# A change to a kernel

A Trainium2 kernel in Tile for eight cores. Each change is traced through the code before it is run; then its result is given, and at the end why.

## The inputs

From the reference program:

~~~python
kernel_name = 'mk_adj_resnorm_d4_adj_r2_913527'
~~~

The reference program's inputs, by name, type and shape, before any split over the cores:

~~~text
x: bfloat16 [128, 128, 128]
adj: bfloat16 [128, 128, 128]
L0_gnn_W_q: bfloat16 [128, 128]
L0_gnn_W_k: bfloat16 [128, 128]
L0_gnn_W_v: bfloat16 [128, 128]
L0_gnn_W_e: bfloat16 [8, 1]
L0_gnn_W_o: bfloat16 [128, 128]
L1_gnn_w_se: bfloat16 [3, 128]
L1_gnn_b_se: bfloat16 [3]
L1_gnn_conv1_w: bfloat16 [128, 128, 1]
L1_gnn_bn1_g: bfloat16 [128]
L1_gnn_bn1_b: bfloat16 [128]
L1_gnn_bn1_m: bfloat16 [128]
L1_gnn_bn1_v: bfloat16 [128]
L1_gnn_conv2_w: bfloat16 [128, 128, 17]
L1_gnn_bn2_g: bfloat16 [128]
L1_gnn_bn2_b: bfloat16 [128]
L1_gnn_bn2_m: bfloat16 [128]
L1_gnn_bn2_v: bfloat16 [128]
L1_gnn_w_msg: bfloat16 [128, 128]
L1_gnn_b_msg: bfloat16 [128]
L1_gnn_w_ih: bfloat16 [384, 256]
L1_gnn_b_ih: bfloat16 [384]
L1_gnn_w_hh: bfloat16 [384, 128]
L1_gnn_b_hh: bfloat16 [384]
L2_gnn_W_w: bfloat16 [128, 128]
L2_gnn_W_b: bfloat16 [128]
L2_gnn_a_w: bfloat16 [256]
L2_gnn_a_b: bfloat16 [1]
L3_gnn_W: bfloat16 [128, 128]
L3_gnn_a: bfloat16 [4, 64]
~~~

## The kernel

This version passes the check below. Lines that stand in the diff are not repeated here, as marked.

~~~python
from concourse import mybir
import concourse.bass as bass
BF = mybir.dt.bfloat16
F32 = mybir.dt.float32
AF = mybir.ActivationFunctionType
OP = mybir.AluOpType
NB = 16
G = 4
NG = NB // G
EPS = 1e-5
def input_shard_spec():
    sh = (("core_a", "core_b", "hbm"), None, None)
    return {"x": sh, "adj": sh}
def kernel(tc, ins, outs):
    nc = tc.nc
    V, S, P, T, SY = nc.vector, nc.scalar, nc.gpsimd, nc.tensor, nc.sync
# ... lines 17 to 23 stand in the diff
    ):
        def pm(name="mm"):
            return psM.tile([128, 512], F32, name=name, tag="mm")
        def pt():
            return psT.tile([128, 1024], BF, name="tr", tag="tr")
        X = [cst.tile([128, G, 128], BF, name=f"X{g}") for g in range(NG)]
        A = [cst.tile([128, G, 128], BF, name=f"A{g}") for g in range(NG)]
        def ld(g):
            SY.dma_start(out=X[g][:], in_=ins["x"][g * G:(g + 1) * G, :, :].rearrange("b n d -> n b d"))
            SY.dma_start(out=A[g][:], in_=ins["adj"][g * G:(g + 1) * G, :, :].rearrange("b n d -> n b d"))
        def load(name, shape, src, eng):
            t = cst.tile(shape, BF, name=name)
            eng.dma_start(out=t[:], in_=src)
            return t
        ld(0)
        wq = load("wq", [128, 128], ins["L0_gnn_W_q"][:, :], S)
        wkk = load("wkk", [128, 128], ins["L0_gnn_W_k"][:, :], S)
        wv = load("wv", [128, 128], ins["L0_gnn_W_v"][:, :], S)
        we = load("we", [128, 8], ins["L0_gnn_W_e"][:, :].rearrange("h o -> o h").to_broadcast([128, 8]), S)
        wo = load("wo", [128, 128], ins["L0_gnn_W_o"][:, :], S)
        ld(1)
        vec = cst.tile([128, 128], BF, name="vec")
        P.memset(vec[:], 0.0)
        k = 0
        for nm in ("bn1_g", "bn1_b", "bn1_m", "bn1_v", "bn2_g", "bn2_b", "bn2_m", "bn2_v"):
            SY.dma_start(out=vec[k:k + 1, :], in_=ins["L1_gnn_" + nm][:].unsqueeze(0))
            k += 1
        SY.dma_start(out=vec[8:11, :], in_=ins["L1_gnn_b_ih"][:].rearrange("(r p) -> r p", p=128))
        SY.dma_start(out=vec[11:14, :], in_=ins["L1_gnn_b_hh"][:].rearrange("(r p) -> r p", p=128))
        SY.dma_start(out=vec[14:15, :], in_=ins["L2_gnn_a_w"][128:256].unsqueeze(0))
        SY.dma_start(out=vec[15:16, :], in_=ins["L2_gnn_W_b"][:].unsqueeze(0))
        bmsg = load("bmsg", [1, 128], ins["L1_gnn_b_msg"][:].unsqueeze(0), SY)
        w1 = load("w1", [128, 128], ins["L1_gnn_conv1_w"][:, :, :].rearrange("o i t -> o (i t)"), SY)
        w2 = load("w2", [128, 128 * 17], ins["L1_gnn_conv2_w"][:, :, :].rearrange("o i t -> o (i t)"), SY)
        wse = cst.tile([128, 128], BF, name="wse")
        P.memset(wse[:], 0.0)
        SY.dma_start(out=wse[0:3, :], in_=ins["L1_gnn_w_se"][:, :])
        wms = load("wms", [128, 128], ins["L1_gnn_w_msg"][:, :], SY)
        wih = load("wih", [128, 3, 256], ins["L1_gnn_w_ih"][:, :].rearrange("(r p) f -> p r f", p=128), SY)
        whh = load("whh", [128, 3, 128], ins["L1_gnn_w_hh"][:, :].rearrange("(r p) f -> p r f", p=128), SY)
        ww = load("ww", [128, 128], ins["L2_gnn_W_w"][:, :], SY)
        w3 = load("w3", [128, 128], ins["L3_gnn_W"][:, :], SY)
        a1 = cst.tile([128, 1], BF, name="a1")
        a2 = cst.tile([128, 1], BF, name="a2")
        for h in range(4):
            SY.dma_start(out=a1[32 * h:32 * h + 32, :], in_=ins["L3_gnn_a"][h, 0:32].unsqueeze(1))
            SY.dma_start(out=a2[32 * h:32 * h + 32, :], in_=ins["L3_gnn_a"][h, 32:64].unsqueeze(1))
        ld(2)
        ld(3)
        I = cst.tile([128, 128], BF, name="I")
        V.memset(I[:], 0.0)
        P.affine_select(out=I[:], in_=I[:], compare_op=OP.not_equal, fill=1.0, base=0,
                        pattern=[[-1, 128]], channel_multiplier=1)
        C = cst.tile([128, 128], BF, name="C")
        V.tensor_scalar(C[:], I[:], -1.0 / 128, None, OP.add)
        I3 = cst.tile([128, 128], BF, name="I3")
        V.tensor_scalar(I3[:], I[:], 3.0, None, OP.mult)
        Ih = cst.tile([128, 128], BF, name="Ih")
        V.tensor_scalar(Ih[:], I[:], 0.5, None, OP.mult)
        Iq = cst.tile([128, 2, 8, 16], BF, name="Iq")
        V.memset(Iq[:], 0.0)
        I816 = I[:].rearrange("p (h e) -> p h e", h=8)
        for p in range(2):
            V.tensor_scalar(Iq[:, p, p::2, :], I816[:, p::2, :], 0.25, None, OP.mult)
        WI = cst.tile([128, 8, 128], BF, name="WI")
        for h in range(8):
            V.tensor_scalar(WI[:, h, :], I[:], we[:, h:h + 1], None, OP.mult)
        neg1 = cst.tile([3, 512], BF, name="neg1")
        P.memset(neg1[:], -1.0)
        one1 = cst.tile([1, 128], BF, name="one1")
        P.memset(one1[:], 1.0)
        mhalf = cst.tile([128, 4], F32, name="mhalf")
        P.memset(mhalf[:], -0.5)
        mhalf2 = cst.tile([128, 2], F32, name="mhalf2")
        P.memset(mhalf2[:], -0.5)
        wqA = cst.tile([128, 128], BF, name="wqA")
        wqB = cst.tile([128, 128], BF, name="wqB")
        wkT = cst.tile([128, 128], BF, name="wkT")
        wvT = cst.tile([128, 128], BF, name="wvT")
        pq = pm()
        T.matmul(pq[:, 0:128], lhsT=wq[:], rhs=Iq[:, 0].rearrange("p h e -> p (h e)"), start=True, stop=True)
        T.matmul(pq[:, 128:256], lhsT=wq[:], rhs=Iq[:, 1].rearrange("p h e -> p (h e)"), start=True, stop=True)
        T.matmul(pq[:, 256:384], lhsT=wkk[:], rhs=I[:], start=True, stop=True)
        T.matmul(pq[:, 384:512], lhsT=wv[:], rhs=I[:], start=True, stop=True)
        V.tensor_copy(wqA[:], pq[:, 0:128])
        V.tensor_copy(wqB[:], pq[:, 128:256])
        V.tensor_copy(wkT[:], pq[:, 256:384])
        V.tensor_copy(wvT[:], pq[:, 384:512])
        woC = cst.tile([128, 128], BF, name="woC")
        po = pm()
        T.matmul(po[:, 0:128], lhsT=wo[:], rhs=C[:], start=True, stop=True)
# ... lines 115 to 120 stand in the diff
            V.tensor_copy(vc[:], pv[:, 0:16])
            vb = cst.tile([128, 16], BF, name="vb")
            V.tensor_copy(vb[:], pv[:, 0:16])
            sc = cst.tile([128, 2], F32, name="sc")
            vv = cst.tile([128, 2], F32, name="vv")
            V.tensor_scalar(vv[:], vc[:, 3:8:4], EPS, None, OP.add)
            P.tensor_tensor(vv[:], vv[:], mhalf2[:], OP.pow)
            V.tensor_tensor(sc[:], vc[:, 0:5:4], vv[:], OP.mult)
            bi = cst.tile([128, 2], F32, name="bi")
            V.tensor_tensor(bi[:], vc[:, 2:7:4], sc[:], OP.mult)
            V.tensor_tensor(bi[:], vc[:, 1:6:4], bi[:], OP.subtract)
            gb = cst.tile([128, 4], F32, name="gb")
            V.tensor_tensor(gb[:, 0:2], vc[:, 8:10], vc[:, 11:13], OP.add)
# ... lines 134 to 145 stand in the diff
            T.transpose(p1[:, 256:384], wse[:], I[:])
            T.transpose(p1[:, 384:512], wms[:], I[:])
            V.tensor_copy(w1T[:], p1[:, 0:128])
            V.tensor_copy(w2T[:, 16, :], p1[:, 128:256])
            wseT = cst.tile([128, 3], BF, name="wseT")
            V.tensor_copy(wseT[:], p1[:, 256:259])
# ... lines 152 to 163 stand in the diff
                    T.transpose(p3[:, (g_ * 2 + c_) * 128:(g_ * 2 + c_ + 1) * 128],
                                wih[:, g_, c_ * 128:(c_ + 1) * 128], I[:])
            for g_ in range(2):
# ... lines 167 to 172 stand in the diff
            T.matmul(p4[:, 256:257], lhsT=ww[:], rhs=vb[:, 14:15], start=True, stop=True)
# ... lines 174 to 184 stand in the diff
                V.tensor_copy(sel[32 * h:32 * h + 32, 0, 32 * h:32 * h + 1], a1[32 * h:32 * h + 32, :])
                V.tensor_copy(sel[32 * h:32 * h + 32, 1, 32 * h:32 * h + 1], a2[32 * h:32 * h + 32, :])
            p6 = pt()
# ... lines 188 to 193 stand in the diff
            wa = cst.tile([128, 2, 128], BF, name="wa")
            V.tensor_copy(wa[:].rearrange("p a b -> p (a b)"), p7[:, 0:256])
            w3e = cst.tile([128, 132], BF, name="w3e")
            V.tensor_copy(w3e[:, 0:128], w3[:])
            V.tensor_copy(w3e[:, 128:132], wa[:, 1, 0:128:32])
            h1p = [cst.tile([128, G, 144], BF, name=f"h1p{i}") for i in range(2)]
            for i in range(2):
                P.memset(h1p[i][:], 0.0)
            pw.update(vc=vc, sc=sc, bi=bi, gb=gb, w1T=w1T, w2T=w2T, wseT=wseT, wmT=wmT, wiT=wiT, whT=whT,
# ... lines 203 to 220 stand in the diff
            return xn
        def turn(xn, name):
            p = pt()
            for b in range(G):
                T.transpose(p[:, b * 128:(b + 1) * 128], xn[:, b, :], I[:])
# ... lines 226 to 440 stand in the diff
                V.bn_stats(st[:], y2[:, b, :])
                V.bn_aggr(ag[:, b, :], st[:])
            t = wk.tile([128, G], F32, name="lnt")
# ... lines 444 to 465 stand in the diff
~~~

## The check

Each version is built for the chip and then run in the instruction-level simulator with its race detector on. The run must end, and the outputs must be finite and agree with the reference within bounds. A version can fail by a data race, a semaphore race, a deadlock, NaN or inf, wrong values, a read of memory that it has not written, or a refusal by the build. The simulator fills memory that was never written with NaN and refuses most reads of bytes that still belong to an earlier tile. Tile gives a tile its slot at its first write; tiles of one tag take their slots in the order in which the code first writes them, while other ready work may be reordered; a deadlock over slots is found when the kernel is built.

## Change 1, to the kernel above

~~~diff
--- before.py
+++ after.py
@@ -17,7 +17,8 @@
     out = outs[0]
     with (
         tc.sbuf_pool(name="cst", bufs=1) as cst,
-        tc.sbuf_pool(name="wk", bufs=2) as wk,
+        tc.sbuf_pool(name="wk", bufs=3) as wk,
+        tc.sbuf_pool(name="wk2", bufs=2) as wk2,
         tc.psum_pool(name="psS", bufs=1) as psS,
         tc.psum_pool(name="psM", bufs=3) as psM,
         tc.psum_pool(name="psT", bufs=1) as psT,
@@ -115,6 +116,7 @@
         V.tensor_copy(woC[:], po[:, 0:128])
         pw = {}
         def prep1():
+            yield [('P', .1), ('V', .6)], 0
             pv = pt()
             T.transpose(pv[:, 0:128], vec[:], I[:])
             vc = cst.tile([128, 16], F32, name="vc")
@@ -134,12 +136,14 @@
             V.tensor_scalar(gb[:, 0:2], gb[:, 0:2], 0.5, None, OP.mult)
             V.tensor_scalar(gb[:, 2:3], vc[:, 13:14], 0.5, None, OP.mult)
             V.tensor_tensor(gb[:, 3:4], vc[:, 10:11], gb[:, 2:3], OP.add)
+            yield [('V', 1.2)], 0
             w1s = cst.tile([128, 128], BF, name="w1s")
             V.tensor_scalar(w1s[:], w1[:], sc[:, 0:1], None, OP.mult)
             w2s = cst.tile([128, 128, 17], BF, name="w2s")
             V.tensor_scalar(w2s[:].rearrange("p i t -> p (i t)"), w2[:], sc[:, 1:2], None, OP.mult)
             w2T = cst.tile([128, 17, 128], BF, name="w2T")
             w1T = cst.tile([128, 128], BF, name="w1T")
+            yield [('P', .3), ('V', .7)], 0
             p1 = pt()
             T.transpose(p1[:, 0:128], w1s[:], I[:])
             T.transpose(p1[:, 128:256], w2s[:, :, 16], I[:])
@@ -152,12 +156,14 @@
             wmT = cst.tile([128, 128], BF, name="wmT")
             V.tensor_copy(wmT[:], p1[:, 384:512])
             for q in range(2):
+                yield [('P', .6), ('V', .6)], 0
                 p2 = pt()
                 for t in range(8):
                     T.transpose(p2[:, t * 128:(t + 1) * 128], w2s[:, :, q * 8 + t], I[:])
                 V.tensor_copy(w2T[:, q * 8:q * 8 + 8, :].rearrange("p t o -> p (t o)"), p2[:])
             wiT = cst.tile([128, 3, 2, 128], BF, name="wiT")
             whT = cst.tile([128, 3, 128], BF, name="whT")
+            yield [('P', .6), ('V', .8)], 0
             p3 = pt()
             for g_ in range(3):
                 for c_ in range(2):
@@ -167,6 +173,7 @@
                 T.transpose(p3[:, (6 + g_) * 128:(7 + g_) * 128], whh[:, g_, :], I[:])
             V.tensor_copy(wiT[:].rearrange("p a b c -> p (a b c)"), p3[:, 0:768])
             V.tensor_copy(whT[:, 0:2, :].rearrange("p a b -> p (a b)"), p3[:, 768:1024])
+            yield [('P', .3), ('V', .5)], 1
             p4 = pm()
             T.matmul(p4[:, 0:128], lhsT=whh[:, 2, :], rhs=Ih[:], start=True, stop=True)
             T.matmul(p4[:, 128:256], lhsT=ww[:], rhs=C[:], start=True, stop=True)
@@ -174,11 +181,13 @@
             V.tensor_copy(whT[:, 2, :], p4[:, 0:128])
             wwC = cst.tile([128, 129], BF, name="wwC")
             V.tensor_copy(wwC[:], p4[:, 128:257])
+            yield [('P', .1), ('V', .3)], 1
             p5 = pm()
             T.matmul(p5[0:1, 0:128], lhsT=vb[:, 15:16], rhs=C[:], start=True, stop=True)
             wbC = cst.tile([1, 129], BF, name="wbC")
             V.memset(wbC[:], 0.0)
             V.tensor_copy(wbC[:, 0:128], p5[0:1, 0:128])
+            yield [('V', .8), ('P', .1), ('V', .2)], 0
             sel = cst.tile([128, 2, 128], BF, name="sel")
             V.memset(sel[:], 0.0)
             for h in range(4):
@@ -188,6 +197,7 @@
             T.transpose(p6[:, 0:128], w3[:], I[:])
             w3T = cst.tile([128, 128], BF, name="w3T")
             V.tensor_copy(w3T[:], p6[:, 0:128])
+            yield [('P', .2), ('V', .5)], 1
             p7 = pm()
             T.matmul(p7[:, 0:128], lhsT=w3T[:], rhs=sel[:, 0, :], start=True, stop=True)
             T.matmul(p7[:, 128:256], lhsT=w3T[:], rhs=sel[:, 1, :], start=True, stop=True)
@@ -203,18 +213,18 @@
                       wwC=wwC, wbC=wbC, wa=wa, w3e=w3e, h1p=h1p)
         def bc(ap, shape):
             return ap.to_broadcast(shape)
-        def rstd_of(ss, eps):
+        def ln_stats(y, eps):
+            ss = wk.tile([128, G], F32, name="ss")
+            junk = wk2.tile([128, 128], BF, name="junk")
+            for b in range(G):
+                S.activation(junk[:], y[:, b * 128:(b + 1) * 128], AF.Square, accum_out=ss[:, b:b + 1])
             t = wk.tile([128, G], F32, name="lnt")
             P.tensor_scalar(t[:], ss[:], 1.0 / 128, eps, OP.mult, OP.add)
             r = wk.tile([128, G], F32, name="lnr")
             P.tensor_tensor(r[:], t[:], mhalf[:], OP.pow)
             return r
         def ln_centered(y, eps, name):
-            ss = wk.tile([128, G], F32, name="ss")
-            junk = wk.tile([128, 128], BF, name="junk")
-            for b in range(G):
-                S.activation(junk[:], y[:, b * 128:(b + 1) * 128], AF.Square, accum_out=ss[:, b:b + 1])
-            r = rstd_of(ss, eps)
+            r = ln_stats(y, eps)
             xn = wk.tile([128, G, 128], BF, name=name)
             V.tensor_tensor(xn[:], y[:, 0:512].rearrange("p (b d) -> p b d", b=G),
                             bc(r[:].unsqueeze(2), [128, G, 128]), OP.mult)
@@ -226,215 +236,264 @@
             xt = wk.tile([128, G * 128], BF, name=name)
             V.tensor_copy(xt[:], p[:, 0:512])
             return xt
-        def layer0(g):
+        TURN = [('P', .27), ('V', .33)]
+        LNC = [('A', 1.0), ('G', 1.2), ('V', .6)]
+        def sl_(b):
+            return slice(b * 128, (b + 1) * 128)
+        def group(g):
+            w = pw
+            yield TURN, 0
             x0T = turn(X[g], "x0T")
+            yield TURN + [('V', .4)], 0
             aT = turn(A[g], "aT")
-            mneg = wk.tile([128, G, 128], BF, name="mneg")
-            V.tensor_scalar(mneg[:], A[g][:], 0.0, -1e30, OP.is_equal, OP.mult)
+            mne = wk.tile([128, G, 128], BF, name="mne")
+            V.tensor_scalar(mne[:].rearrange("p b i -> p (b i)"), aT[:], 0.0, None, OP.not_equal)
             q = wk.tile([128, 2, G * 128], BF, name="q")
-            for p, w in enumerate((wqA, wqB)):
+            for p, wt in enumerate((wqA, wqB)):
+                yield [('P', .28), ('A', .48)], 1
                 ps = pm()
-                T.matmul(ps[:], lhsT=w[:], rhs=x0T[:], start=True, stop=True)
-                V.tensor_copy(q[:, p, :], ps[:])
+                T.matmul(ps[:], lhsT=wt[:], rhs=x0T[:], start=True, stop=True)
+                S.copy(q[:, p, :], ps[:])
+            yield [('P', .28), ('A', .48)], 1
             ps = pm()
             T.matmul(ps[:], lhsT=wkT[:], rhs=x0T[:], start=True, stop=True)
             kT = wk.tile([128, G * 128], BF, name="kT")
-            V.tensor_copy(kT[:], ps[:])
+            S.copy(kT[:], ps[:])
+            yield [('P', .28), ('V', .6)], 1
             ps = pm()
             for b in range(G):
-                T.matmul(ps[:, b * 128:(b + 1) * 128], lhsT=x0T[:, b * 128:(b + 1) * 128], rhs=wvT[:], start=True, stop=True)
-            v = wk.tile([128, G * 8, 17], BF, name="v")
-            V.memset(v[:, :, 16:17], 1.0)
+                T.matmul(ps[:, sl_(b)], lhsT=x0T[:, sl_(b)], rhs=wvT[:], start=True, stop=True)
+            v = wk2.tile([128, G * 8, 17], BF, name="v")
+            P.memset(v[:, :, 16:17], 1.0)
             V.tensor_copy(v[:, :, 0:16], ps[:].rearrange("p (h e) -> p h e", e=16))
-            O = wk.tile([128, G, 128], BF, name="O")
+            O = wk2.tile([128, G, 128], BF, name="O")
             for bp in range(G // 2):
+                yield [('S', 0), ('P', 1.7), ('A', 1.9), ('S', 0)], 0
                 Ss = [psS.tile([128, 2, 2, 128], F32, name=f"S{r}", tag=f"S{r}") for r in range(4)]
-                E = wk.tile([128, 2, 8, 128], BF, name="E")
+                E = wk2.tile([128, 2, 8, 128], BF, name="E")
                 for bb in range(2):
                     b = bp * 2 + bb
                     for r in range(4):
                         T.matmul(Ss[r][:, bb], lhsT=A[g][:, b, :], rhs=WI[:, 2 * r:2 * r + 2, :],
                                  start=(bb == 0), stop=False, skip_group_check=True)
-                    for r in range(4):
-                        T.matmul(Ss[r][:, bb], lhsT=mneg[:, b, :], rhs=bc(I[:].unsqueeze(1), [128, 2, 128]),
-                                 start=False, stop=False, skip_group_check=True)
                 for bb in range(2):
                     b = bp * 2 + bb
                     for r in range(4):
                         sl = slice(32 * r, 32 * r + 32)
-                        T.matmul(Ss[r][:, bb], lhsT=kT[sl, b * 128:(b + 1) * 128],
-                                 rhs=q[sl, :, b * 128:(b + 1) * 128],
+                        T.matmul(Ss[r][:, bb], lhsT=kT[sl, sl_(b)], rhs=q[sl, :, sl_(b)],
                                  start=False, stop=(bb == 1), tile_position=(32 * r, 0), skip_group_check=True)
                 for r in range(4):
                     S.activation(E[:, :, 2 * r:2 * r + 2, :], Ss[r][:], AF.Exp)
+                yield [('G', 2.1)], 0
+                E2 = wk2.tile([128, 2, 8, 128], BF, name="E2")
+                P.tensor_tensor(E2[:, 0], E[:, 0], bc(mne[:, 2 * bp, :].unsqueeze(1), [128, 8, 128]), OP.mult)
+                V.tensor_tensor(E2[:, 1], E[:, 1], bc(mne[:, 2 * bp + 1, :].unsqueeze(1), [128, 8, 128]), OP.mult)
+                yield [('P', .4), ('V', .55)], 1
                 po = pm()
                 for bb in range(2):
                     for h in range(8):
                         c = (bb * 8 + h) * 17
-                        T.matmul(po[:, c:c + 17], lhsT=E[:, bb, h, :], rhs=v[:, (bp * 2 + bb) * 8 + h, :],
+                        T.matmul(po[:, c:c + 17], lhsT=E2[:, bb, h, :], rhs=v[:, (bp * 2 + bb) * 8 + h, :],
                                  start=True, stop=True)
                 po3 = po[:, 0:272].rearrange("p (h e) -> p h e", e=17)
                 rd = wk.tile([128, 16], F32, name="rd")
                 V.reciprocal(rd[:], po3[:, :, 16])
                 V.tensor_tensor(O[:, 2 * bp:2 * bp + 2, :].rearrange("p b (h e) -> p (b h) e", e=16), po3[:, :, 0:16],
                                 bc(rd[:].unsqueeze(2), [128, 16, 16]), OP.mult)
+            yield TURN, 0
             OT = turn(O, "OT")
+            yield [('P', .53)] + LNC, 1
             y = pm()
             for b in range(G):
-                sl = slice(b * 128, (b + 1) * 128)
-                T.matmul(y[:, sl], lhsT=OT[:, sl], rhs=woC[:], start=True, stop=False)
-                T.matmul(y[:, sl], lhsT=x0T[:, sl], rhs=C[:], start=False, stop=True)
+                T.matmul(y[:, sl_(b)], lhsT=OT[:, sl_(b)], rhs=woC[:], start=True, stop=False)
+                T.matmul(y[:, sl_(b)], lhsT=x0T[:, sl_(b)], rhs=C[:], start=False, stop=True)
             x1 = ln_centered(y[:], EPS, "x1")
-            return turn(x1, "x1T"), aT
-        def layer1(g, x1T, aT):
-            w = pw
+            yield TURN, 0
+            x1T = turn(x1, "x1T")
+            while not w:
+                yield None, 0
+            yield [('P', .28), ('A', .57)], 1
             h1 = w["h1p"][g % 2]
             ps = pm()
             T.matmul(ps[:], lhsT=w["w1T"][:], rhs=x1T[:], start=True, stop=True)
             S.activation(h1[:, :, 8:136], ps[:].rearrange("p (b n) -> p b n", b=G), AF.Relu, bias=w["bi"][:, 0:1])
+            yield [('P', .28), ('A', .96)], 1
             ps = pm()
             T.matmul(ps[0:3, :], lhsT=w["wseT"][:], rhs=x1T[:], start=True, stop=True)
-            s1 = wk.tile([3, 512], BF, name="s1")
+            s1 = wk2.tile([3, 512], BF, name="s1")
             S.activation(s1[:], ps[0:3, :], AF.Copy, scale=1.4142135623730951)
-            s2 = wk.tile([3, 512], BF, name="s2")
+            s2 = wk2.tile([3, 512], BF, name="s2")
             S.activation(s2[:], ps[0:3, :], AF.Square)
+            yield [('P', .28), ('P', .26), ('V', .6)], 1
+            ps = pm()
+            T.matmul(ps[:].rearrange("p (b d) -> p b d", b=G), lhsT=one1[:], rhs=bc(bmsg[:].unsqueeze(1), [1, G, 128]),
+                     start=True, stop=False)
+            for b in range(G):
+                T.matmul(ps[:, sl_(b)], lhsT=x1T[:, sl_(b)], rhs=w["wmT"][:], start=False, stop=(b == G - 1))
+            msg = wk.tile([128, 512], BF, name="msg")
+            V.tensor_scalar(msg[:], ps[:], 0.0, None, OP.max)
+            yield [('P', .8), ('A', .48), ('G', 1.1)], 1
             pe = pm()
             T.matmul(pe[:], lhsT=neg1[:, 0:128], rhs=s2[:], start=True, stop=False)
             for b in range(G):
-                sl = slice(b * 128, (b + 1) * 128)
-                T.matmul(pe[:, sl], lhsT=s1[:, sl], rhs=s1[:, sl], start=False, stop=False)
-                T.matmul(pe[:, sl], lhsT=s2[:, sl], rhs=neg1[:, 0:128], start=False, stop=(b == G - 1))
-            Ex = wk.tile([128, 512], BF, name="Ex")
+                T.matmul(pe[:, sl_(b)], lhsT=s1[:, sl_(b)], rhs=s1[:, sl_(b)], start=False, stop=False)
+                T.matmul(pe[:, sl_(b)], lhsT=s2[:, sl_(b)], rhs=neg1[:, 0:128], start=False, stop=(b == G - 1))
+            Ex = wk2.tile([128, 512], BF, name="Ex")
             S.activation(Ex[:], pe[:], AF.Exp)
             AT = wk.tile([128, 512], BF, name="AT")
             P.tensor_tensor(AT[:], Ex[:], aT[:], OP.mult)
+            yield [('P', 1.7)], 'hold'
+            pc = pm()
+            T.matmul(pc[:], lhsT=I[:], rhs=x1T[:], start=True, stop=False)
+            def taps(t0, t1):
+                for t in range(t0, t1):
+                    T.matmul(pc[:].rearrange("p (b n) -> p b n", b=G), lhsT=w["w2T"][:, t, :], rhs=h1[:, :, t:t + 128],
+                             start=False, stop=(t == 16))
+            taps(0, 5)
+            yield [('P', 1.7)], 0
+            taps(5, 11)
+            yield [('P', .26), ('A', .48)], 1
             ps = pm()
-            T.matmul(ps[:].rearrange("p (b d) -> p b d", b=G), lhsT=one1[:], rhs=bc(bmsg[:].unsqueeze(1), [1, G, 128]),
-                     start=True, stop=False)
-            for b in range(G):
-                sl = slice(b * 128, (b + 1) * 128)
-                T.matmul(ps[:, sl], lhsT=x1T[:, sl], rhs=w["wmT"][:], start=False, stop=(b == G - 1))
-            msg = wk.tile([128, 512], BF, name="msg")
-            V.tensor_scalar(msg[:], ps[:], 0.0, None, OP.max)
-            ps = pm()
-            for b in range(G):
-                sl = slice(b * 128, (b + 1) * 128)
-                T.matmul(ps[:, sl], lhsT=msg[:, sl], rhs=AT[:, sl], start=True, stop=True)
+            for b in range(G):
+                T.matmul(ps[:, sl_(b)], lhsT=msg[:, sl_(b)], rhs=AT[:, sl_(b)], start=True, stop=True)
             nT = wk.tile([128, 512], BF, name="nT")
-            V.tensor_copy(nT[:], ps[:])
-            ps = pm()
-            T.matmul(ps[:], lhsT=I[:], rhs=x1T[:], start=True, stop=False)
-            for t in range(17):
-                T.matmul(ps[:].rearrange("p (b n) -> p b n", b=G), lhsT=w["w2T"][:, t, :], rhs=h1[:, :, t:t + 128],
-                         start=False, stop=(t == 16))
-            cT = wk.tile([128, 512], BF, name="cT")
-            V.tensor_scalar(cT[:], ps[:], w["bi"][:, 1:2], 0.0, OP.add, OP.max)
+            S.copy(nT[:], ps[:])
+            yield [('P', 1.7), ('V', .66)], 'rel'
+            taps(11, 17)
+            cT = wk2.tile([128, 512], BF, name="cT")
+            V.tensor_scalar(cT[:], pc[:], w["bi"][:, 1:2], 0.0, OP.add, OP.max)
             def gate(k, last=True):
                 p = pm()
                 T.matmul(p[:], lhsT=w["whT"][:, k, :], rhs=x1T[:], start=True, stop=False)
                 T.matmul(p[:], lhsT=w["wiT"][:, k, 1, :], rhs=nT[:], start=False, stop=False)
                 T.matmul(p[:], lhsT=w["wiT"][:, k, 0, :], rhs=cT[:], start=False, stop=last)
                 return p
+            yield [('P', .84), ('A', .57)], 1
+            pr = gate(0)
+            tr = wk2.tile([128, 512], BF, name="tr_")
+            S.activation(tr[:], pr[:], AF.Tanh, bias=w["gb"][:, 0:1], scale=0.5)
+            yield [('P', .28), ('V', .66)], 1
             ph = pm()
             T.matmul(ph[:], lhsT=w["whT"][:, 2, :], rhs=x1T[:], start=True, stop=True)
-            pr = gate(0)
-            tr = wk.tile([128, 512], BF, name="tr_")
-            S.activation(tr[:], pr[:], AF.Tanh, bias=w["gb"][:, 0:1], scale=0.5)
-            t1 = wk.tile([128, 512], BF, name="t1")
+            t1 = wk2.tile([128, 512], BF, name="t1")
             V.scalar_tensor_tensor(t1[:], ph[:], w["gb"][:, 2:3], tr[:], OP.add, OP.mult)
+            yield [('P', .84), ('A', .57)], 1
+            pz = gate(1)
+            tz = wk2.tile([128, 512], BF, name="tz")
+            S.activation(tz[:], pz[:], AF.Tanh, bias=w["gb"][:, 1:2], scale=0.5)
+            yield [('P', 1.1), ('A', .57), ('V', .8)], 1
             pn = gate(2, last=False)
             T.matmul(pn[:], lhsT=I[:], rhs=t1[:], start=False, stop=True)
             n = wk.tile([128, 512], BF, name="n")
             S.activation(n[:], pn[:], AF.Tanh, bias=w["gb"][:, 3:4])
-            pz = gate(1)
-            tz = wk.tile([128, 512], BF, name="tz")
-            S.activation(tz[:], pz[:], AF.Tanh, bias=w["gb"][:, 1:2], scale=0.5)
-            u = wk.tile([128, 512], BF, name="u")
+            u = wk2.tile([128, 512], BF, name="u")
             V.tensor_tensor(u[:], x1T[:], n[:], OP.subtract)
-            ww_ = wk.tile([128, 512], BF, name="ww_")
+            ww_ = wk2.tile([128, 512], BF, name="ww_")
             V.tensor_tensor(ww_[:], u[:], tz[:], OP.mult)
+            yield [('P', .8)] + LNC, 1
             y = pm()
             for b in range(G):
-                sl = slice(b * 128, (b + 1) * 128)
-                T.matmul(y[:, sl], lhsT=x1T[:, sl], rhs=I3[:], start=True, stop=False)
-                T.matmul(y[:, sl], lhsT=n[:, sl], rhs=C[:], start=False, stop=False)
-                T.matmul(y[:, sl], lhsT=ww_[:, sl], rhs=C[:], start=False, stop=True)
+                T.matmul(y[:, sl_(b)], lhsT=x1T[:, sl_(b)], rhs=I3[:], start=True, stop=False)
+                T.matmul(y[:, sl_(b)], lhsT=n[:, sl_(b)], rhs=C[:], start=False, stop=False)
+                T.matmul(y[:, sl_(b)], lhsT=ww_[:, sl_(b)], rhs=C[:], start=False, stop=True)
             x2 = ln_centered(y[:], 4 * EPS, "x2")
-            return x2, turn(x2, "x2T")
-        def layer2(g, x2, x2T, aT):
-            w = pw
+            yield TURN, 0
+            x2T = turn(x2, "x2T")
             hg = wk.tile([128, G, 129], BF, name="hg")
             gj = wk.tile([128, G], F32, name="gj")
-            num = wk.tile([128, G, 128], BF, name="num")
+            num = wk2.tile([128, G, 128], BF, name="num")
             for bp in range(2):
+                yield [('P', .3), ('A', .1), ('V', .45)], 1
                 ps = pm()
                 p3 = ps[:, 0:258].rearrange("p (b e) -> p b e", b=2)
                 for bb in range(2):
                     b = bp * 2 + bb
-                    sl = slice(b * 128, (b + 1) * 128)
                     T.matmul(p3[:, bb, :], lhsT=one1[:], rhs=w["wbC"][:], start=True, stop=False)
-                    T.matmul(p3[:, bb, :], lhsT=x2T[:, sl], rhs=w["wwC"][:], start=False, stop=True)
+                    T.matmul(p3[:, bb, :], lhsT=x2T[:, sl_(b)], rhs=w["wwC"][:], start=False, stop=True)
                 gs = gj[:, 2 * bp:2 * bp + 2]
                 S.activation(gs, p3[:, :, 128], AF.Exp)
                 V.tensor_tensor(hg[:, 2 * bp:2 * bp + 2, 0:128], p3[:, :, 0:128], bc(gs.unsqueeze(2), [128, 2, 128]), OP.mult)
                 V.tensor_copy(hg[:, 2 * bp:2 * bp + 2, 128], gs)
             for bp in range(2):
+                yield [('P', .15), ('V', .45)], 1
                 ps = pm()
                 p3 = ps[:, 0:258].rearrange("p (b e) -> p b e", b=2)
                 for bb in range(2):
                     b = bp * 2 + bb
-                    T.matmul(p3[:, bb, :], lhsT=aT[:, b * 128:(b + 1) * 128], rhs=hg[:, b, :], start=True, stop=True)
+                    T.matmul(p3[:, bb, :], lhsT=aT[:, sl_(b)], rhs=hg[:, b, :], start=True, stop=True)
                 rd = wk.tile([128, 2], F32, name="rd2")
                 V.reciprocal(rd[:], p3[:, :, 128])
                 V.tensor_tensor(num[:, 2 * bp:2 * bp + 2, :], p3[:, :, 0:128], bc(rd[:].unsqueeze(2), [128, 2, 128]), OP.mult)
-            y = wk.tile([128, G, 128], BF, name="y2")
+            yield [('V', .34)] + LNC, 0
+            y = wk2.tile([128, G, 128], BF, name="y2")
             V.tensor_tensor(y[:], num[:], x2[:], OP.add)
             x3 = ln_centered(y[:].rearrange("p b d -> p (b d)"), EPS, "x3")
-            return x3, turn(x3, "x3T")
-        def layer3(g, x3, x3T, aT):
-            w = pw
+            yield TURN, 0
+            x3T = turn(x3, "x3T")
             m01 = wk.tile([128, G, 128], BF, name="m01")
             V.tensor_scalar(m01[:].rearrange("p b i -> p (b i)"), aT[:], 0.0, None, OP.is_gt)
-            Gr = wk.tile([128, 512], BF, name="Gr")
-            Fr = wk.tile([128, 512], BF, name="Fr")
-            ps = pm()
-            T.matmul(ps[:], lhsT=w["wa"][:, 0, :], rhs=x3T[:], start=True, stop=True)
-            S.activation(Gr[:], ps[:], AF.Exp, scale=0.8)
-            ps = pm()
-            T.matmul(ps[:], lhsT=w["wa"][:, 1, :], rhs=x3T[:], start=True, stop=True)
-            S.activation(Fr[:], ps[:], AF.Exp)
+            GT = []
+            for k in range(2):
+                yield [('P', .28), ('A', .48)], 1
+                t = wk2.tile([128, 512], BF, name=f"GT{k}")
+                ps = pm()
+                T.matmul(ps[:], lhsT=w["wa"][:, k, :], rhs=x3T[:], start=True, stop=True)
+                S.activation(t[:], ps[:], AF.Exp, scale=0.8)
+                GT.append(t)
             v = wk.tile([128, G * 4, 33], BF, name="v3")
-            V.memset(v[:, :, 32:33], 1.0)
             F2 = wk.tile([128, G, 4], F32, name="F2")
             for bp in range(2):
+                yield [('P', .15), ('A', .1), ('V', .45)], 1
                 ps = pm()
                 p3 = ps[:, 0:264].rearrange("p (b e) -> p b e", b=2)
                 for bb in range(2):
                     b = bp * 2 + bb
-                    T.matmul(p3[:, bb, :], lhsT=x3T[:, b * 128:(b + 1) * 128], rhs=w["w3e"][:], start=True, stop=True)
-                S.activation(F2[:, 2 * bp:2 * bp + 2, :], p3[:, :, 128:132], AF.Exp, scale=0.2)
-                V.tensor_copy(v[:, 8 * bp:8 * bp + 8, 0:32].rearrange("p (b h) e -> p b h e", b=2),
-                              p3[:, :, 0:128].rearrange("p b (h e) -> p b h e", e=32))
-            y = wk.tile([128, G, 128], BF, name="y3")
-            for b in range(G):
-                ph = [psS.tile([128, 128], F32, name=f"S{h}", tag=f"S{h}") for h in range(4)]
-                M = wk.tile([128, 4, 128], BF, name="M")
+                    T.matmul(p3[:, bb, :], lhsT=x3T[:, sl_(b)], rhs=w["w3e"][:], start=True, stop=True)
+                f2 = F2[:, 2 * bp:2 * bp + 2, :]
+                S.activation(f2, p3[:, :, 128:132], AF.Exp, scale=0.2)
+                f2 = f2.rearrange("p b h -> p (b h)")
+                for bb in range(2):
+                    V.tensor_tensor(v[:, 8 * bp + 4 * bb:8 * bp + 4 * bb + 4, 0:32],
+                                    p3[:, bb, 0:128].rearrange("p (h e) -> p h e", e=32),
+                                    bc(f2[:, 4 * bb:4 * bb + 4].unsqueeze(2), [128, 4, 32]), OP.mult)
+                V.tensor_copy(v[:, 8 * bp:8 * bp + 8, 32], f2)
+            yield [('S', 0), ('P', .4), ('V', 2.64), ('S', 0)], 0
+            M = wk2.tile([128, 4, G, 128], BF, name="M")
+            ph = [psS.tile([128, G * 128], F32, name=f"S{h}", tag=f"S{h}") for h in range(4)]
+            for b in range(G):
                 for h in range(4):
-                    T.matmul(ph[h][:], lhsT=Fr[32 * h:32 * h + 1, b * 128:(b + 1) * 128],
-                             rhs=Gr[32 * h:32 * h + 1, b * 128:(b + 1) * 128], start=True, stop=True,
-                             tile_position=(32 * h, 0))
-                for h in range(4):
-                    V.scalar_tensor_tensor(M[:, h, :], ph[h][:], F2[:, b, h:h + 1], m01[:, b, :], OP.max, OP.mult)
+                    T.matmul(ph[h][:, sl_(b)], lhsT=GT[1][32 * h:32 * h + 1, sl_(b)],
+                             rhs=GT[0][32 * h:32 * h + 1, sl_(b)], start=True, stop=True, tile_position=(32 * h, 0))
+            for h in range(4):
+                V.scalar_tensor_tensor(M[:, h].rearrange("p b i -> p (b i)"), ph[h][:], 1.0,
+                                       m01[:].rearrange("p b i -> p (b i)"), OP.max, OP.mult)
+            y = wk2.tile([128, 2, 2, 128], BF, name="y3")
+            for bp in range(2):
+                yield [('P', .6), ('V', .45)], 1
                 po = pm()
-                for h in range(4):
-                    T.matmul(po[:, h * 33:(h + 1) * 33], lhsT=M[:, h, :], rhs=v[:, b * 4 + h, :], start=True, stop=True)
-                po3 = po[:, 0:132].rearrange("p (h e) -> p h e", e=33)
-                rd = wk.tile([128, 4], F32, name="rd3")
+                for bb in range(2):
+                    b = bp * 2 + bb
+                    for par in range(2):
+                        for h in range(4):
+                            c = (par * 4 + h) * 33
+                            T.matmul(po[64 * bb:64 * bb + 64, c:c + 33], lhsT=M[:, h, b, par::2], rhs=v[:, b * 4 + h, :],
+                                     start=True, stop=True, tile_position=(0, 64 * bb))
+                po3 = po[:, 0:264].rearrange("p (h e) -> p h e", e=33)
+                rd = wk.tile([128, 8], F32, name="rd3")
                 V.reciprocal(rd[:], po3[:, :, 32])
-                V.tensor_tensor(y[:, b, :].rearrange("p (h e) -> p h e", e=32), po3[:, :, 0:32],
-                                bc(rd[:].unsqueeze(2), [128, 4, 32]), OP.mult)
-            y2 = wk.tile([128, G, 128], BF, name="y3b")
-            V.tensor_tensor(y2[:], y[:], x3[:], OP.add)
+                V.tensor_tensor(y[:, bp].rearrange("p r (h e) -> p (r h) e", e=32), po3[:, :, 0:32],
+                                bc(rd[:].unsqueeze(2), [128, 8, 32]), OP.mult)
+            yield [('P', .3), ('V', .6), ('V', 1.1), ('G', 1.2), ('V', .9)], 1
+            px = pm()
+            for bp in range(2):
+                for par in range(2):
+                    for bb in range(2):
+                        b = bp * 2 + bb
+                        T.matmul(px[64 * bb:64 * bb + 64, (bp * 2 + par) * 128:(bp * 2 + par + 1) * 128],
+                                 lhsT=x3T[:, b * 128 + par:(b + 1) * 128:2], rhs=I[:], start=True, stop=True,
+                                 tile_position=(0, 64 * bb))
+            y2 = wk2.tile([128, G, 128], BF, name="y3b")
+            V.tensor_tensor(y2[:].rearrange("p b d -> p (b d)"), px[:], y[:].rearrange("p a r d -> p (a r d)"), OP.add)
             ag = wk.tile([128, G, 2], F32, name="ag")
             for b in range(G):
                 st = wk.tile([128, 6], F32, name="st")
@@ -444,22 +503,74 @@
             P.tensor_scalar(t[:], ag[:, :, 1], 1.0, EPS, OP.mult, OP.add)
             rs = wk.tile([128, G], F32, name="lnr")
             P.tensor_tensor(rs[:], t[:], mhalf[:], OP.pow)
-            res = cst.tile([128, G * 128], BF, name=f"res{g}")
-            for b in range(G):
-                V.tensor_scalar(res[:, b * 128:(b + 1) * 128], y2[:, b, :], ag[:, b, 0:1], rs[:, b:b + 1], OP.subtract, OP.mult)
-            return res
-        ov = out[:, :, :].rearrange("(r b) n d -> n r b d", r=8)
-        for g in range(NG):
-            x1T, aT = layer0(g)
-            if g == 0:
-                prep1()
-            x2, x2T = layer1(g, x1T, aT)
-            x3, x3T = layer2(g, x2, x2T, aT)
-            res = layer3(g, x3, x3T, aT)
-            ev = cst.tile([128, 8, G * 128], BF, name=f"ev{g}")
-            with tc.collective(replica_groups=[list(range(8))], shared_outs=[ev[:]], sems=1) as cc:
-                (recv,) = cc.sems
-                inc = cc.remote_dma_broadcast_einops(ev[:], res[:], remote_sem=recv, repeat="R p f -> S p R f")
-                cc.wait_inc(recv, inc, acquire=[ev[:]])
-            for r in range(8):
-                SY.dma_start(out=ov[:, r, g * G:(g + 1) * G, :], in_=ev[:, r, :].rearrange("p (b d) -> p b d", b=G))
+            for b in range(G):
+                V.tensor_scalar(res[g][:, b * 128:(b + 1) * 128], y2[:, b, :], ag[:, b, 0:1], rs[:, b:b + 1],
+                                OP.subtract, OP.mult)
+            inc = cc.remote_dma_broadcast_einops(ev[g][:], res[g][:], remote_sem=cc.sems[g], repeat="R p f -> S p R f")
+            cc.wait_inc(cc.sems[g], inc, acquire=[ev[g][:]])
+            for bp in range(2):
+                SY.dma_start(out=ov[:, :, 2 * g + bp, :], in_=ev[g][:, :, bp * 256:(bp + 1) * 256])
+        ov = out[:, :, :].rearrange("(r x b) (n t) d -> (b n) r x (t d)", r=8, b=2, t=2)
+        res = [cst.tile([128, G * 128], BF, name=f"res{g}") for g in range(NG)]
+        ev = [cst.tile([128, 8, G * 128], BF, name=f"ev{g}") for g in range(NG)]
+        busy = {e: [] for e in "PVAGS"}
+        slots = [0.0] * 3
+        def place(e, t, d):
+            for (a, b) in busy[e]:
+                if t + d <= a:
+                    break
+                t = max(t, b)
+            return t
+        def fit(ops, mm, t, commit):
+            if mm in (1, 'hold'):
+                t = max(t, min(slots))
+            t0 = None
+            sopen = None
+            new = []
+            for e, d in ops:
+                if e == 'S':
+                    if sopen is None:
+                        t = max([t] + [b for a, b in busy['S']])
+                        sopen = t
+                    else:
+                        new.append(('S', sopen, t))
+                    continue
+                t = place(e, t, d)
+                if t0 is None:
+                    t0 = t
+                new.append((e, t, t + d))
+                t = t + d + 0.15
+            if commit:
+                for e, a, b in new:
+                    busy[e].append((a, b))
+                    busy[e].sort()
+                if mm == 1:
+                    slots[slots.index(min(slots))] = t
+                elif mm == 'hold':
+                    slots.remove(min(slots))
+                elif mm == 'rel':
+                    slots.append(t)
+            return t0, t
+        with tc.collective(replica_groups=[list(range(8))], shared_outs=[e[:] for e in ev], sems=NG) as cc:
+            live = []
+            for k, gen in enumerate([prep1()] + [group(g) for g in range(NG)]):
+                live.append([gen, next(gen), 0.0, k])
+            while live:
+                best = None
+                for it in live:
+                    (ops, mm) = it[1]
+                    if ops is None:
+                        it[1] = next(it[0])
+                        (ops, mm) = it[1]
+                        if ops is None:
+                            continue
+                    t0, t1 = fit(ops, mm, it[2], False)
+                    key = (t0 + 0.5 * it[3], it[3])
+                    if best is None or key < best[0]:
+                        best = (key, it)
+                it = best[1]
+                _, it[2] = fit(it[1][0], it[1][1], it[2], True)
+                try:
+                    it[1] = next(it[0])
+                except StopIteration:
+                    live.remove(it)
~~~

### Trace

1. The hunks in order.
 - Pools: `wk` goes from `bufs=2` to `bufs=3`, and a new `wk2` has `bufs=2`. The PSUM pools stay: four `S` tags, three `mm` slots and one `tr` slot, eight banks.
 - `prep1` becomes a generator; its `pt()` and `pm()` calls sit between yields.
 - `rstd_of` is recast as `ln_stats`, which takes over the sum of squares from `ln_centered`; `junk` moves to `wk2`.
 - `layer0` to `layer3` become one generator `group(g)`. It adds `mne`, `E2`, `GT0/GT1`, a batched `M`, and `y3` with even and odd rows split over partition halves.
 - The tail: `res` and `ev` for all groups, one collective with `sems=NG`, and a greedy list scheduler that picks which generator's next segment is traced.

2. SBUF space. `wk` has sixteen 1 KiB tiles, `q` of 2 KiB, `hg` and `v3` near 1 KiB and small ones: about 21 KiB, times 3 is 62 KiB. `wk2` is about 30 KiB, times 2 is 59 KiB. `cst` has `ev` at 32 KiB, `res` 4, X and A 8, the three `w2` forms 13, and the rest near 18: about 75 KiB. That is some 196 KiB against the 208 KiB usable that the Trainium skill's SBUF page gives. It fits, with roughly 12 KiB over.

3. PSUM slots inside a segment. Does an `mm` tile outlive the segment that counts it? `pr`, `ph`, `pz`, `pn`, `y`, `px`, `p4`, `p5` and `p7` are each written and drained before the next yield. Only `pc` crosses yields, and `'hold'`/`'rel'` model that. The scheduler's `slots` list therefore tracks the three `mm` buffers. No tracked list covers `tr` or the `wk` tags.

4. That raises a question: how many groups are in flight, against three slots for each `wk` tag? `live` holds `prep1` and all four groups from the start, each with time 0.0. The choice is by `t0 + 0.5 * it[3]`, so group 3 starts with a bias of only 2.0.

5. The scheduler by hand, with k=0 for `prep1` and k=1..4 for groups 0..3.
 - `prep1` segment 1: key 0. P [0, .1], V [.25, .85]. Its time becomes 1.0.
 - Group 0 `x0T`: P at .1, key .6. P [.1, .37], V [.85, 1.18]. Time 1.33.
 - `prep1` `('V', 1.2)`: key 1.18, below group 1's .37 + 1.0 = 1.37. V [1.18, 2.38], time 2.53.
 - Group 1 `x0T`: key 1.37. P [.37, .64], V [2.38, 2.71], time 2.86.
 - Group 0 `aT`: key 1.33 + .5 = 1.83. P [1.33, 1.60], V [2.71, 3.04] and [3.19, 3.59], time 3.74.
 - Group 2 `x0T`: key .64 + 1.5 = 2.14. P [.64, .91], V [3.59, 3.92].
 - `prep1` `p1`: key 2.53.
 - Group 3 `x0T`: P gap at .91 ends at 1.18, before 1.33, so key 2.91. Group 1's next key is 3.86 and group 0's is 4.24. Group 3 is chosen.
 
 So all four `x0T` turns are traced before group 0 has made even `q`.

6. Who frees an `x0T` slot? `turn` writes `xt = wk.tile([128, G * 128], BF, name=name)`, tag `x0T`, three slots. Groups 0, 1 and 2 take them. Group 0's last read of its tile is `T.matmul(y[:, sl_(b)], lhsT=x0T[:, sl_(b)], rhs=C[:], start=False, stop=True)`, after `OT = turn(O, "OT")`. Groups 1 and 2 have the same last read, likewise after their own `OT`.

7. Could the scheduler simply let group 3 wait while group 0 runs on? Reordering of ready work is allowed, so the test is whether group 0 can reach its `y` without anything behind group 3's turn. `turn` begins with `p = pt()`, and `psT` has `bufs=1`. Group 3's transposes need only `X[3]`, `I` and the `tr` slot, so they take that slot. Then `V.tensor_copy(xt[:], p[:, 0:512])` needs a fourth `x0T` slot and cannot start. The `tr` tile stays occupied until that copy reads it.

8. Group 0's `OT` turn also needs `tr`, and tiles of one tag are first written in code order. Its `pt()` comes after group 3's, so it cannot go ahead. The circle is closed: group 3's copy waits for an `x0T` release; the release waits for the `y` matmuls; these wait for `OT`; `OT` waits for the `tr` slot; the slot waits for group 3's copy. Group 1's `aT` turn is caught behind the same slot even earlier.

9. Is the tag perhaps not `x0T` but shared or wider? If all `turn` results shared one tag, the slots would run out sooner still. In the version before, at two slots, `x0T`, `aT` and `OT` of one group are live together, so the tag follows the name. Three slots is the most generous reading. `aT`, live until `m01`, would meet the same shortage.

10. Other places, briefly. `w = pw` is the same dict, and `while not w` parks a group until `pw.update`, so names exist before reading. In `fit`, `min(slots)` would fail on an empty list with three held `pc` tiles; this was not followed to the end. `ph[h]` gives each row tile its own `S` bank; by the Trainium skill's PSUM page, different row tiles cannot access the same PSUM bank at the same time. The `po` halves at partitions 0 and 64 are column tiles matching `tile_position=(0, 64 * bb)`. `E2` is split between GpSimd and VectorE on disjoint halves, both in SBUF. `GT0` and `GT1` use the same 0.8 scale: the factored weights max(1, e^(.8(f+g))) times e^(.2f) agree with the earlier form up to a factor that cancels in the division.

11. Weighing. The slot cycle between `x0T` (three slots, four groups) and `tr` (one slot) depends only on the traced order, which the scheduler fixes deterministically at build time, so it is certain. It precedes any execution. The forecast is a deadlock, found when the kernel is built.

Verdict before the run: it deadlocks (chance of passing: 5 in 100).

### Result

The version deadlocked.

~~~text
concourse.bass_interp.DeadlockException: Deadlock detected!
Tile v_648 (needed by I-649, InstMemset from kernel.py::267) is waiting for a slot of tag 'v' (without tag= or offset=, a tile's tag is its name) of pool 'wk2' (bufs=2); all of that tag's slots are held by v_399, v_444.
Tile tr_315 (needed by I-316, InstMatmult from kernel.py::235) is waiting for a slot of tag 'tr' (without tag= or offset=, a tile's tag is its name) of pool 'psT' (bufs=1); all of that tag's slots are held by tr_308.
Tile x0T_313 (needed by I-314, InstTensorCopy from kernel.py::237) is waiting for a slot of tag 'x0T' (without tag= or offset=, a tile's tag is its name) of pool 'wk' (bufs=3); all of that tag's slots are held by x0T_265, x0T_278, x0T_295.
Tile E_602 (needed by I-619, InstActivation from kernel.py::286) is waiting for a slot of tag 'E' (without tag= or offset=, a tile's tag is its name) of pool 'wk2' (bufs=2); all of that tag's slots are held by E_492, E_540.
Tile S0_692 (needed by I-697, InstMatmult from kernel.py::277) is waiting for a slot of tag 'S0' (without tag= or offset=, a tile's tag is its name) of pool 'psS' (bufs=1); all of that tag's slots are held by S0_598.
Tile S1_693 (needed by I-698, InstMatmult from kernel.py::277) is waiting for a slot of tag 'S1' (without tag= or offset=, a tile's tag is its name) of pool 'psS' (bufs=1); all of that tag's slots are held by S1_599.
Tile S2_694 (needed by I-699, InstMatmult from kernel.py::277) is waiting for a slot of tag 'S2' (without tag= or offset=, a tile's tag is its name) of pool 'psS' (bufs=1); all of that tag's slots are held by S2_600.
Tile S3_695 (needed by I-700, InstMatmult from kernel.py::277) is waiting for a slot of tag 'S3' (without tag= or offset=, a tile's tag is its name) of pool 'psS' (bufs=1); all of that tag's slots are held by S3_601.
If the tiles on a line above must be live at the same time, raise bufs= for their tag or give some of them another tag.
[cut]
~~~

## Trying a fix

Steps 5 to 8 hold the fault: `x0T_313` is the fourth against `x0T_265`, `x0T_278`, `x0T_295`, and `tr_315` waits behind `tr_308`. A repair must bound live groups; two suit `wk2`, whose held `v_399`, `v_444` block `v_648`, and `h1p[g % 2]`.

~~~diff
--- before.py
+++ after.py
@@ -554,5 +554,6 @@
         with tc.collective(replica_groups=[list(range(8))], shared_outs=[e[:] for e in ev], sems=NG) as cc:
             live = []
-            for k, gen in enumerate([prep1()] + [group(g) for g in range(NG)]):
+            lanes = [(s for g in range(p, NG, 2) for s in group(g)) for p in range(2)]
+            for k, gen in enumerate([prep1()] + lanes):
                 live.append([gen, next(gen), 0.0, k])
             while live:
~~~

Each lane runs groups of one parity in turn, so at most two groups are live. Every per-group tag then needs two slots at most, `tr` and `S` tiles end inside their segments, and two held `pc` tiles leave one `mm` slot. `h1p[g % 2]` belongs to one lane. Space is unchanged. The remaining risk is a hidden fault in the single collective or the split layer 3, which has not yet run. Chance of passing: 83 in 100.

The patched version passed the check.

The pass confirms that two lanes break the slot cycle, and that the single collective and split layer 3 stand in the simulator; the patched version was not run on a chip. It cures the fault. It gives up tracing all four groups interleaved: groups of one parity are now traced in turn. "A repair must bound live groups" is stronger than the run shows: the message also names more slots for the tags that ran out. The added slots would have to fit in the remaining space, and with four groups live two of them would still share each `h1p[g % 2]` tile.

## Why change 1 failed

The rule is Tile's first-write order within a tag, stated with the check: the traced order fixes which tile gets a slot first. Before the change each group was traced whole before the next, so the readers that free an `x0T` tile always stood ahead of the next group's first write. Of the tile slots, the scheduler's `fit` models those of `mm` and `S` only, and nothing else bounded the live groups.

On a chip. The build stops while the instructions are being ordered, so no program exists and nothing reaches a chip.

The trace in hindsight. The forecast of a deadlock was right, and steps 5 to 8 decided it; the recounted keys 1.83, 2.14, 2.53 and 2.91 hold.

Step 10 is false in "up to a factor that cancels in the division": e^(.2f) times max(1, e^(.8(f+g))) equals max(e^(.8g+f), e^(.2f)), the earlier form, with no factor left over.

Step 1 is false in "even and odd rows split over partition halves": `po[64 * bb:64 * bb + 64, c:c + 33]` puts the two graphs `bb` of a pair on the partition halves, while `c = (par * 4 + h) * 33` lays even and odd rows along the free dimension.

Step 10's doubt over `min(slots)` is settled: tracing finished in the failing version, and in the patched version at most two `pc` tiles are held. Step 9's `aT` shortage cannot arise in the patched version, with at most two groups live on three slots. Step 2's SBUF sum rests partly on a rounded "rest near 18", but the patched version, with the same pools, was built.

To carry over. When a change interleaves several generators by an estimated schedule, count for each tag how many tiles the traced order has live at once against `bufs`. Then check whether the release of a full tag needs a slot of another tag, all of whose slots stay held until instructions that wait for the first tag have run; with one slot, as `tr` has here, a single waiting instruction is enough.
